# A change to a kernel

A Trainium2 kernel in raw Bass. Each change is traced through the code before it is run; then its result is given, and at the end why.

## The kernel

This version passes the check below. Parts that the changes do not touch are left out, as marked.

~~~python
from contextlib import ExitStack
import numpy as np
import concourse.bass as bass
from concourse import mybir
F32 = mybir.dt.float32
F16 = mybir.dt.float16
I32 = mybir.dt.int32
ACT = mybir.ActivationFunctionType
ALU = mybir.AluOpType
P = 128
H_SCALE = 2.0 ** 8
W_SCALE = 2.0 ** 7
G_SCALE = H_SCALE * W_SCALE
EPS = 1e-5
LO = 32
WARM = 6
GATE_I, GATE_F, GATE_G, GATE_O = range(4)
BANKS = ((GATE_I, GATE_F), (GATE_G, GATE_O))
def build_program(nc, x, src, rel, turned_x, src_by_step, step_columns, src_cols, rel_cols, dst_cols, norm_cols,
                  turned_wih, turned_whh, turned_lin, bih, bhh, bl, rgcn_w, out):
    N, C = x.shape
    E = src.shape[0]
    T = E // N
    NR = rgcn_w.shape[0]
    K = N // P
    G = 4 * C
    HN = N // 2
    UN = 4
    IT = (T - 1) // UN
    SPAN = (T - 1) // 2
    DIRECT = (1, 1 + SPAN)
    DEEP = 5
    RUNS = (SPAN - 1) // DEEP
    SLOTS = DEEP * K
    fetched = [(l, t) for l in range(2) for t in range(1, T) if t not in DIRECT]
    TILES = E // P
    BATCH = 4
    FIRST = BATCH
# ... lines 39 to 42 left out
    NM, NG, NPE = len(order), seen["G"], seen["P"]
    ET = TILES // NM
    PT = ET * NPE + FIRST
    GT = ET * NG
    MS = NM // 2
    GB = NG // 2
    NB = NR * K
    assert C == P and (T - 1) % UN == 0 and RUNS * DEEP == SPAN - 1 and TILES == PT + GT and N == G and MS + FIRST <= 2 * SLOTS
    gate_table = [nc.dram_tensor(f"gate_table{l}", (N, 2 * G), F16, kind="Internal").ap() for l in range(2)]
    msg_table = nc.dram_tensor("msg_table", (N, NR * C), F32, kind="Internal").ap()
    msg_rows = msg_table.rearrange("n (r c) -> (n r) c", c=C)
    code_table = nc.dram_tensor("code_table", (PT, P), F16, kind="Internal").ap()
    with ExitStack() as ctx:
        early = ctx.enter_context(ExitStack())
        def sb_early(name, shape, dt):
            return early.enter_context(nc.sbuf_tensor(name, shape, dt))
        def sb(name, shape, dt):
            return ctx.enter_context(nc.sbuf_tensor(name, shape, dt))
        def sem(name):
            return ctx.enter_context(nc.semaphore(name))
        def pair(name):
            return [sem(f"{name}_{h}") for h in range(2)]
        gates = ctx.enter_context(nc.psum_tensor("gates", [P, 2, 2, 2 * HN], F32))
        work = ctx.enter_context(nc.psum_tensor("work", [P, 4, 512], F32))
        gate_bank = [gates[:, b // 2, b % 2, :] for b in range(4)]
        table_bank = [[gate_bank[2], gate_bank[3], work[:, 2, :], work[:, 3, :]],
                      [work[:, 0, :], work[:, 1, :], work[:, 3, :], gate_bank[2]]]
        sum_bank = [work[:, b, 0:HN] for b in (3, 2)]
        whhT = [sb_early(f"whhT{l}", [P, G], F32) for l in range(2)]
        lin_in = sb_early("lin_in", [P, 4, C], F32)
        src0_in = sb_early("src0_in", [P, N], I32)
        src_direct = sb_early("src_direct", [P, 2, N], I32)
        src_direct16 = sb_early("src_direct16", [P, 2, N], F16)
        bias_in = sb_early("bias_in", [1, 2, 2, G], F32)
        bias_sum = sb_early("bias_sum", [1, 2, G], F32)
        early.close()
        code_onehot = sb("code_onehot", [P, 2, NB, BATCH * P], F16)
        msg_hi = sb("msg_hi", [P, MS + FIRST, C], F16)
        x_nodes = sb("x_nodes", [P, K, C], F32)
        bias_parts = sb("bias_parts", [LO + 1, 2, G], F16)
        bl1_col = sb("bl1_col", [P, 1], F32)
        bl2_row = sb("bl2_row", [1, C], F32)
        rgcn_sb = sb("rgcn_sb", [P, NR, C], F32)
        src_steps = sb("src_steps", [P, T, K], I32)
        src_edges = sb("src_edges", [P, GT], I32)
        rel_edges = sb("rel_edges", [P, GT], I32)
        msg_index = sb("msg_index", [P, GT], I32)
        src_tiles = sb("src_tiles", [PT, P], I32)
        rel_tiles = sb("rel_tiles", [PT, P], I32)
        code_tiles = sb("code_tiles", [PT, P], F16)
        dst_edges = sb("dst_edges", [P, TILES], I32)
        norm_edges = sb("norm_edges", [P, TILES], F32)
        dst_f = sb("dst_f", [P, TILES], F32)
        ident = sb("ident", [P, P], F32)
        ident_scaled = sb("ident_scaled", [P, P], F16)
        ones_row = sb("ones_row", [1, P], F32)
        ones16 = sb("ones16", [LO + 1, P], F16)
        zeros16 = sb("zeros16", [P, 512], F16)
        node_iota_i = sb("node_iota_i", [P, N], I32)
        node_iota = sb("node_iota", [P, N], F16)
        block_iota_i = sb("block_iota_i", [P, NB], I32)
        block_iota = sb("block_iota", [P, NB], F32)
        xT = sb("xT", [P, N], F32)
        wihT = [sb(f"wihT{l}", [P, G], F32) for l in range(2)]
        whh_hi = [sb(f"whh_hi{l}", [P, G], F16) for l in range(2)]
        whh_lo = [sb(f"whh_lo{l}", [P, G], F16) for l in range(2)]
        linT = sb("linT", [P, 4, C], F32)
        src0_row = sb("src0_row", [P, N], F16)
        src_onehot = sb("src_onehot", [P, 3, K, N], F16)
        table_sb = sb("table_sb", [P, K, 2, G], F16)
# ... lines 113 to 120 left out
        h_full = sb("h_full", [P, 2, HN], F32)
        h_hi = sb("h_hi", [P, 2, HN], F16)
        h_lo = sb("h_lo", [P, 2, HN], F16)
        h1T = sb("h1T", [P, N], F32)
        y = sb("y", [P, K, C], F32)
        stats = sb("stats", [P, K, 6], F32)
        mean_var = sb("mean_var", [P, K, 2], F32)
        var_eps = sb("var_eps", [P, K], F32)
        std = sb("std", [P, K], F32)
        rstd = sb("rstd", [P, K], F32)
        x2 = sb("x2", [P, K, C], F32)
        x2T = sb("x2T", [P, N], F32)
        table2_sb = sb("table2_sb", [P, K, NR * C], F32)
        table2_hi = sb("table2_hi", [P, K, NR * C], F16)
        table2_lo = sb("table2_lo", [P, K, NR * C], F16)
        edge_rows = sb("edge_rows", [P, NG, C], F32)
        msg_lo = sb("msg_lo", [P, MS + FIRST, C], F16)
        dst_onehot = [rows[:, s // 2, s % 2, :] for s in range(MS + FIRST)]
        code = sb("code", [P, (PT + BATCH) * P], F16)
        aggT = sb("aggT", [P, N], F32)
        result = sb("result", [P, K, C], F32)
        x_loaded = sem("x_loaded")
# ... lines 143 to 148 left out
        bl_loaded = sem("bl_loaded")
        rgcn_loaded = sem("rgcn_loaded")
        nodes_loaded = sem("nodes_loaded")
# ... lines 152 to 178 left out
        o_ready = pair("o_ready")
# ... lines 180 to 184 left out
        h_lo_ready = pair("h_lo_ready")
        sage_done = sem("sage_done")
        h1T_ready = sem("h1T_ready")
        ln = sem("ln")
        ln_std = sem("ln_std")
        x2_ready = sem("x2_ready")
        x2_turned = sem("x2_turned")
        x2T_ready = sem("x2T_ready")
        msg_projected = sem("msg_projected")
        msg_taken = sem("msg_taken")
        msg_stored = sem("msg_stored")
        table2_hi_ready = sem("table2_hi_ready")
        table2_lo_ready = sem("table2_lo_ready")
        edge_rows_in = [sem(f"edge_rows_in{s}") for s in range(NG)]
# ... lines 199 to 205 left out
        agg_turned = sem("agg_turned")
        result_ready = sem("result_ready")
        result_stored = sem("result_stored")
        def edge_column(i, m):
            by_pe, n = order[m]
            return bass.ds(i * NPE + (FIRST + n) if by_pe else i * NG + (PT + n), 1)
        def unscaled(by_pe, n):
            return gate_bank[n % 4][:, 0:C] if by_pe else edge_rows[:, n, :]
        def steps_done(l, t):
            return l * T + t + 1
        def store_half(engine, h):
            engine.wait_ge(result_ready, 2 * (h + 1))
            engine.dma_start(out[h * HN:(h + 1) * HN, :].rearrange("(k p) c -> p k c", p=P),
                             result[:, 2 * h:2 * (h + 1), :]).then_inc(result_stored, 16)
        block = ctx.enter_context(nc.Block())
        @block.sync
        def _(sp):
            def store_chunk(l, k):
                sp.wait_ge(table_lo, l * K + k + 1)
                sp.dma_start(gate_table[l][k * P:(k + 1) * P, :],
                             table_sb[:, k, :, :].rearrange("p a g -> p (a g)")).then_inc(table_stored, 16)
            sp.dma_start(xT[:, :], turned_x).then_inc(x_loaded, 16)
            sp.dma_start(src0_in[:, :], src_by_step[0, :].partition_broadcast(P)).then_inc(src0_loaded, 16)
            sp.dma_start(bias_in[:, 0, 0, :], bih[0].rearrange("(a g) -> a g", a=1)).then_inc(bias_loaded[0], 16)
            sp.dma_start(src_steps[:, :, :], step_columns).then_inc(src_loaded, 16)
            sp.dma_start(whhT[0][:, :], turned_whh[0]).then_inc(whh_loaded[0], 16)
            sp.dma_start(lin_in[:, :, :], turned_lin).then_inc(lin_loaded, 16)
            for e, t in enumerate(DIRECT):
                sp.dma_start(src_direct[:, e, :], src_by_step[t, :].partition_broadcast(P)
                             ).then_inc(src_direct_loaded, 16)
            sp.dma_start(wihT[1][:, :], turned_wih[1]).then_inc(wih_loaded[1], 16)
            sp.dma_start(whhT[1][:, :], turned_whh[1]).then_inc(whh_loaded[1], 16)
            sp.dma_start(bias_in[:, 1, 0, :], bih[1].rearrange("(a g) -> a g", a=1)).then_inc(bias_loaded[1], 16)
            sp.dma_start(bias_in[:, 1, 1, :], bhh[1].rearrange("(a g) -> a g", a=1)).then_inc(bias_loaded[1], 16)
            sp.dma_start(bl1_col[:, :], bl[0].rearrange("(p a) -> p a", a=1)).then_inc(bl_loaded, 16)
            sp.dma_start(bl2_row[:, :], bl[1].rearrange("(a c) -> a c", a=1)).then_inc(bl_loaded, 16)
            for k in range(K):
                store_chunk(0, k)
            sp.dma_start(rgcn_sb[:, :, :], rgcn_w.rearrange("r i o -> i r o")).then_inc(rgcn_loaded, 16)
            sp.dma_start(x_nodes[:, :, :], x.rearrange("(k p) c -> p k c", p=P)).then_inc(nodes_loaded, 16)
            for buf, a in ((src_tiles, src), (rel_tiles, rel)):
                sp.dma_start(buf[:, :], a[0:PT * P].rearrange("(t p) -> t p", p=P)).then_inc(edges_loaded, 16)
            for buf, a in ((src_edges, src_cols[:, PT:]), (rel_edges, rel_cols[:, PT:]),
                           (dst_edges, dst_cols), (norm_edges, norm_cols)):
                sp.dma_start(buf[:, :], a).then_inc(edges_loaded, 16)
            sp.wait_ge(code_computed, 1)
            sp.dma_start(code_table, code_tiles[:, :]).then_inc(code_stored, 16)
            sp.wait_ge(code_stored, 16)
            sp.wait_ge(h_full_ready[0], T // 2)
            for t in range(0, PT, BATCH):
                sp.dma_start(code[:, t * P:(t + BATCH) * P],
                             code_table[t:t + BATCH, :].rearrange("t p -> (t p)").partition_broadcast(P)
                             ).then_inc(code_loaded, 16)
            for k in range(K):
                store_chunk(1, k)
            for k in range(K):
                sp.wait_ge(msg_taken, k + 1)
                sp.dma_start(msg_table[k * P:(k + 1) * P, :], table2_sb[:, k, :]).then_inc(msg_stored, 16)
            store_half(sp, 0)
            sp.wait_ge(result_stored, 32)
        @block.gpsimd
        def _(pool):
            pool.memset(ident[:, :], 0.0).then_inc(ident_ready, 1)
            pool.wait_ge(ident_ready, 1)
            pool.affine_select(out=ident[:, :], in_=ident[:, :], compare_op=ALU.not_equal, fill=1.0, base=0,
                               pattern=[[-1, P]], channel_multiplier=1).then_inc(ident_ready, 1)
            pool.iota(node_iota_i[:, :], pattern=[[1, N]], base=0, channel_multiplier=0).then_inc(iota_ready, 1)
            pool.iota(block_iota_i[:, :], pattern=[[P, NB]], base=0, channel_multiplier=1).then_inc(iota_ready, 1)
            pool.wait_ge(iota_ready, 2)
            pool.tensor_copy(block_iota[:, :], block_iota_i[:, :]).then_inc(iota_ready, 1)
            pool.wait_ge(src_loaded, 16)
            for turn, (l, t) in enumerate(fetched):
                j = turn % DEEP
                if turn == 0 or fetched[turn - 1][0] != l:
                    pool.wait_ge(table_stored, 16 * K * (l + 1))
                if turn >= DEEP:
                    pool.wait_ge(gates1[1], steps_done(*fetched[turn - DEEP]))
                for k in range(K):
                    pool.indirect_dma_start(
                        rows[:, j * K + k, :, :].rearrange("p a g -> p (a g)"), None, gate_table[l],
                        bass.IndirectOffsetOnAxis(src_steps[:, t, k:k + 1], axis=0)
                        ).then_inc(rows_in[j * K + k], 16)
            pool.wait_ge(edge_ready, 2)
            pool.wait_ge(msg_stored, 16 * K)
            position = [m for m, (by_pe, _) in enumerate(order) if not by_pe]
            for i in range(ET):
                for n in range(NG):
                    if i > 0:
                        pool.wait_ge(msg_lo_ready, (i - 1) * NM + FIRST + position[n] + 1)
                    pool.indirect_dma_start(
                        edge_rows[:, n, :], None, msg_rows,
                        bass.IndirectOffsetOnAxis(msg_index[:, i * NG + n:i * NG + n + 1], axis=0)
                        ).then_inc(edge_rows_in[n], 16)
        @block.scalar
        def _(act):
# ... lines 301 to 303 left out
            def table_parts(l):
                if l == 1:
                    act.wait_ge(table_stored, 16 * K)
                for k in range(K):
                    act.wait_ge(projected, l * K + k + 1)
                    act.activation(table_sb[:, k, 0, :], table_bank[l][k], ACT.Copy).then_inc(table_hi, 1)
            table_parts(0)
            def tanh_of_cell(h, counted):
                act.wait_ge(c_ready[h], counted)
                act.activation(tanh_c[:, h, :], cell[:, h, :], ACT.Tanh).then_inc(tanh_ready[h], 1)
            def high_of_h(h, counted):
                act.wait_ge(h_full_ready[h], counted)
                act.activation(h_hi[:, h, :], h_full[:, h, :], ACT.Copy).then_inc(h_hi_ready[h], 1)
            def gates_i_f(h, counted, scale):
                act.wait_ge(gates0[h], counted)
                act.activation(act_if[:, h, :], gates[:, h, 0, :], ACT.Sigmoid, scale=scale).then_inc(if_ready[h], 1)
            def gate_g(h, counted, scale):
                act.wait_ge(gates1[h], counted)
                act.activation(act_g[:, h, :], gates[:, h, 1, 0:HN], ACT.Tanh, scale=scale).then_inc(g_ready[h], 1)
            def gate_o(h, scale):
                act.activation(act_o[:, h, :], gates[:, h, 1, HN:], ACT.Sigmoid, scale=scale).then_inc(o_ready[h], 1)
            for l in range(2):
                gates_i_f(0, l * T + 1, 1.0)
# ... lines 327 to 330 left out
                if l == 0:
                    act.wait_ge(lin_loaded, 16)
                    for a, scale in enumerate((1 / H_SCALE, 1.0) * 2):
                        act.activation(linT[:, a, :], lin_in[:, a, :], ACT.Copy, scale=scale).then_inc(lin_ready, 1)
                gates_i_f(1, l * T + 1, 1.0)
                gate_g(1, l * T + 1, 1.0)
# ... lines 337 to 350 left out
                        tanh_of_cell(1, now)
                def sage_relu(h):
                    act.wait_ge(sage_done, h + 1)
                    act.activation(h1T[:, h * HN:(h + 1) * HN], work[:, 2, h * HN:(h + 1) * HN], ACT.Relu,
                                   bias=bl1_col[:, :]).then_inc(h1T_ready, 1)
                if l == 0:
                    act.wait_ge(bl_loaded, 32)
                    sage_relu(0)
                    sage_relu(1)
                    table_parts(1)
            act.preload_act_table(ACT.Sqrt)
            def norm_std(which):
                act.wait_ge(ln, which * (2 * K + 4) + 2 * K + 3)
                act.activation(std[:, :], var_eps[:, :], ACT.Sqrt).then_inc(ln_std, 1)
            norm_std(0)
            for k in range(K):
                act.wait_ge(x2_turned, k + 1)
                act.activation(x2T[:, k * P:(k + 1) * P], work[:, k, 0:P], ACT.Copy).then_inc(x2T_ready, 1)
            for k in range(0, K, 2):
                act.wait_ge(msg_projected, k + 1)
                if k >= 2:
                    act.wait_ge(msg_taken, k)
                act.activation(table2_sb[:, k, :], gate_bank[k][:, 0:NR * C], ACT.Copy).then_inc(msg_taken, 1)
            for k in range(K):
                act.wait_ge(msg_taken, k + 1)
                act.activation(table2_hi[:, k, :], table2_sb[:, k, :], ACT.Copy).then_inc(table2_hi_ready, 1)
            def message_hi(slot, column, tile):
                act.activation(msg_hi[:, slot, :], unscaled(*tile), ACT.Copy,
                               scale=norm_edges[:, column]).then_inc(msg_hi_ready, 1)
            for n in range(FIRST):
                act.wait_ge(pe_gathered, n + 1)
# ... lines 382 to 397 left out
        def _(dve):
            def split_whh(l):
                dve.wait_ge(whh_loaded[l], 16)
                dve.tensor_scalar(whh_hi[l][:, :], whhT[l][:, :], W_SCALE, None,
                                  op0=ALU.mult).then_inc(whh_ready, 1)
                dve.wait_ge(whh_ready, 2 * l + 1)
                dve.scalar_tensor_tensor(whh_lo[l][:, :], whhT[l][:, :], W_SCALE, whh_hi[l][:, :],
                                         op0=ALU.mult, op1=ALU.subtract).then_inc(whh_ready, 1)
            def table_parts(l):
                for k in range(K):
                    dve.wait_ge(table_hi, l * K + k + 1)
                    dve.tensor_tensor(table_sb[:, k, 1, :], table_bank[l][k], table_sb[:, k, 0, :],
                                      ALU.subtract).then_inc(table_lo, 1)
            def split_bias(l):
                dve.wait_ge(bias_loaded[l], 32)
                dve.tensor_tensor(bias_sum[:, l, :], bias_in[:, l, 0, :], bias_in[:, l, 1, :],
                                  ALU.add).then_inc(bias_ready, 1)
                dve.wait_ge(bias_zeroed, 1)
                dve.wait_ge(bias_ready, 3 * l + 1)
                dve.tensor_copy(bias_parts[0:1, l, :], bias_sum[:, l, :]).then_inc(bias_ready, 1)
                dve.wait_ge(bias_ready, 3 * l + 2)
                dve.tensor_tensor(bias_parts[LO:LO + 1, l, :], bias_sum[:, l, :], bias_parts[0:1, l, :],
                                  ALU.subtract).then_inc(bias_ready, 1)
            dve.memset(zeros16[:, :], 0.0).then_inc(warm_ready, 1)
            dve.memset(ones16[:, :], 1.0)
            dve.memset(bias_parts[:, :, :], 0.0).then_inc(bias_zeroed, 1)
            dve.memset(ones_row[:, :], 1.0)
            split_bias(0)
            dve.wait_ge(src0_loaded, 16)
            dve.tensor_copy(src0_row[:, :], src0_in[:, :]).then_inc(src0_row_ready, 1)
            dve.wait_ge(iota_ready, 3)
            dve.wait_ge(src0_row_ready, 1)
            for b in range(K):
                dve.tensor_scalar(src_onehot[:, 0, b, :], src0_row[:, :], block_iota[:, b:b + 1], None,
                                  op0=ALU.is_equal).then_inc(src0_ready, 1)
            dve.wait_ge(ident_ready, 2)
            dve.tensor_scalar(ident_scaled[:, :], ident[:, :], G_SCALE, None, op0=ALU.mult).then_inc(ident16_ready, 1)
            table_parts(0)
            def direct_onehot(e):
                for b in range(K):
                    ins = dve.tensor_scalar(src_onehot[:, 1 + e, b, :], src_direct16[:, e, :], block_iota[:, b:b + 1],
                                            G_SCALE, op0=ALU.is_equal, op1=ALU.mult)
                ins.then_inc(direct_ready[e], 1)
# ... lines 441 to 444 left out
            def prepare_edges():
                dve.tensor_copy(node_iota[:, :], node_iota_i[:, :])
                dve.memset(code[:, PT * P:], 0.0)
                dve.wait_ge(edges_loaded, 96)
                dve.scalar_tensor_tensor(code_tiles[:, :], rel_tiles[:, :], float(N), src_tiles[:, :],
                                         op0=ALU.mult, op1=ALU.add).then_inc(code_computed, 1)
                dve.tensor_copy(dst_f[:, :], dst_edges[:, :]).then_inc(edge_ready, 1)
                dve.scalar_tensor_tensor(msg_index[:, :], src_edges[:, :], float(NR), rel_edges[:, :],
                                         op0=ALU.mult, op1=ALU.add).then_inc(edge_ready, 1)
            def build_code(edges, buffer, b):
                dve.tensor_scalar(code_onehot[:, buffer, b, :], code[:, edges], block_iota[:, b:b + 1], None,
                                  op0=ALU.is_equal).then_inc(code_onehot_ready, 1)
            def new_h(h, counted):
                dve.wait_ge(tanh_ready[h], counted)
                dve.scalar_tensor_tensor(h_full[:, h, :], act_o[:, h, :], H_SCALE, tanh_c[:, h, :],
                                         op0=ALU.mult, op1=ALU.mult).then_inc(h_full_ready[h], 1)
            def low_of_h(h, counted):
                dve.wait_ge(h_hi_ready[h], counted)
                dve.tensor_tensor(h_lo[:, h, :], h_full[:, h, :], h_hi[:, h, :], ALU.subtract
                                  ).then_inc(h_lo_ready[h], 1)
            def first_cell(h):
                dve.wait_ge(g_ready[h], l * T + 1)
                dve.tensor_tensor(cell[:, h, :], act_if[:, h, 0:HN], act_g[:, h, :], ALU.mult).then_inc(c_ready[h], 1)
            def build_codes(blocks):
                if l == 1:
                    for b in blocks:
                        build_code(slice(0, BATCH * P), 0, b)
            for l in range(2):
# ... lines 473 to 479 left out
                    split_whh(0)
                    split_bias(1)
                low_of_h(0, l * T + 1)
                build_codes(range(8, NB))
                first_cell(1)
                new_h(1, l * T + 1)
                if l == 0:
                    split_whh(1)
                    prepare_edges()
                    direct_onehot(1)
                def products(h):
                    dve.wait_ge(if_ready[h], now)
                    dve.tensor_tensor(prod_fc[:, h, :], act_if[:, h, HN:], cell[:, h, :], ALU.mult)
                    dve.wait_ge(g_ready[h], now)
                    dve.tensor_tensor(prod_ig[:, h, :], act_if[:, h, 0:HN], act_g[:, h, :], ALU.mult
                                      ).then_inc(ig_ready[h], 1)
                def new_cell(h):
                    dve.wait_ge(ig_ready[h], step)
                    dve.tensor_tensor(cell[:, h, :], prod_ig[:, h, :], prod_fc[:, h, :], ALU.add
                                      ).then_inc(c_ready[h], 1)
# ... lines 500 to 511 left out
                if l == 0:
                    table_parts(1)
            steps = [0]
            def link(ins):
                steps[0] += 1
                ins.then_inc(ln, 1)
            def layer_norm(which, summed, first, residual, dest, ready):
                for h in range(2):
                    chunks = (2 * h, 2 * h + 1)
                    dve.wait_ge(summed, first + h)
                    link(dve.tensor_tensor(y[:, 2 * h:2 * (h + 1), :], sum_bank[h].rearrange("p (k c) -> p k c", k=2),
                                           residual[:, 2 * h:2 * (h + 1), :], ALU.add))
                    dve.wait_ge(ln, steps[0])
                    for k in chunks:
                        link(dve.bn_stats(stats[:, k, :], y[:, k, :]))
                    for k in chunks:
                        dve.wait_ge(ln, steps[0] - 1)
                        link(dve.bn_aggr(mean_var[:, k, :], stats[:, k, :]))
                dve.wait_ge(ln, steps[0])
                link(dve.tensor_scalar(var_eps[:, :], mean_var[:, :, 1], EPS, None, op0=ALU.add))
                dve.wait_ge(ln_std, which + 1)
                link(dve.reciprocal(rstd[:, :], std[:, :]))
                dve.wait_ge(ln, steps[0])
                for k in range(K):
                    dve.tensor_scalar(dest[:, k, :], y[:, k, :], mean_var[:, k, 0:1], rstd[:, k:k + 1],
                                      op0=ALU.subtract, op1=ALU.mult).then_inc(ready, 1)
            dve.wait_ge(nodes_loaded, 16)
            layer_norm(0, sage_done, 3, x_nodes, x2, x2_ready)
            for k in range(1, K, 2):
                dve.wait_ge(msg_projected, k + 1)
                dve.wait_ge(msg_taken, k)
                dve.tensor_copy(table2_sb[:, k, :], gate_bank[k][:, 0:NR * C]).then_inc(msg_taken, 1)
            for k in range(K):
                dve.wait_ge(table2_hi_ready, k + 1)
                dve.tensor_tensor(table2_lo[:, k, :], table2_sb[:, k, :], table2_hi[:, k, :],
                                  ALU.subtract).then_inc(table2_lo_ready, 1)
            def onehot_of_destination(slot, column):
                dve.tensor_scalar(dst_onehot[slot], node_iota[:, :], dst_f[:, column], None,
                                  op0=ALU.is_equal).then_inc(onehot_ready, 1)
            def message_lo(slot, column, tile):
                dve.scalar_tensor_tensor(msg_lo[:, slot, :], unscaled(*tile), norm_edges[:, column],
                                         msg_hi[:, slot, :], op0=ALU.mult, op1=ALU.subtract
                                         ).then_inc(msg_lo_ready, 1)
            for n in range(FIRST):
# ... lines 556 to 566 left out
                    message_lo(m % MS, edge_column(i, m), tile)
                    half, b = m // MS, m % MS
                    if b == 0:
                        dve.wait_ge(pe_gathered, i * NPE + (half + 1) * BATCH)
                    if b < NB:
                        build_code(bass.ds(i * (NPE * P) + (half + 2) * BATCH * P, BATCH * P), half, b)
            layer_norm(1, agg_turned, 1, x2, result, result_ready)
        @block.tensor
        def _(pe):
            def add_bias(l, k, first=False, last=False):
                return pe.matmul(table_bank[l][k], ones16[:, :], bias_parts[:, l, :], start=first, stop=last,
                                 skip_group_check=True)
            def project(l, inT, k, first=False, last=False):
                return pe.matmul(table_bank[l][k], inT[:, k * P:(k + 1) * P], wihT[l][:, :], start=first, stop=last,
                                 skip_group_check=True)
            def keep_warm(bank, n):
                for _ in range(n):
                    pe.matmul(bank, zeros16[:, 0:P], zeros16[:, :], start=True, stop=True)
            pe.wait_ge(warm_ready, 1)
            keep_warm(work[:, 0, :], WARM)
            def step0_gates(l, h, blocks):
                for k in blocks:
                    for b in range(2):
                        for q, gate in enumerate(BANKS[b]):
                            for part in range(2):
                                mm = pe.matmul(gates[:, h, b, q * HN:(q + 1) * HN],
                                               table_sb[:, k, part, gate * P:(gate + 1) * P],
                                               src_onehot[:, 0, k, h * HN:(h + 1) * HN],
                                               start=(k == 0 and q == 0 and part == 0),
                                               stop=(k == K - 1 and q == 1 and part == 1), skip_group_check=True)
                        if k == K - 1:
                            mm.then_inc((gates0, gates1)[b][h], 1)
            pe.wait_ge(x_loaded, 16)
            pe.wait_ge(wih_loaded[0], 16)
            for k in range(K):
                project(0, xT, k, first=True)
                pe.wait_ge(bias_ready, 3)
                add_bias(0, k, last=True).then_inc(projected, 1)
            pe.wait_ge(src0_ready, K)
            for k in range(K):
                pe.wait_ge(table_lo, k + 1)
                step0_gates(0, 0, (k,))
            step0_gates(0, 1, range(K))
            pe.wait_ge(ident16_ready, 1)
            pe.wait_ge(whh_ready, 2)
            pe.wait_ge(lin_ready, 4)
            pe.matmul(work[:, 2, :], linT[:, 1, :], xT[:, :], start=True, stop=False, skip_group_check=True)
            for l in range(2):
                hi, lo = whh_hi[l], whh_lo[l]
                def input_part(h, b):
                    for q, gate in enumerate(BANKS[b]):
                        for k in range(2):
                            for part in range(2):
                                mm = pe.matmul(gates[:, h, b, q * HN + k * P:q * HN + (k + 1) * P],
                                               rows[:, j * K + 2 * h + k, part, gate * P:(gate + 1) * P],
                                               ident_scaled[:, :], start=(q == 0 and k == 0 and part == 0),
                                               stop=False, skip_group_check=True)
                    return mm
                def products(h, b, weights, state, last=False):
                    for q, gate in enumerate(BANKS[b]):
                        for w in weights:
                            mm = pe.matmul(gates[:, h, b, q * HN:(q + 1) * HN], w[:, gate * P:(gate + 1) * P],
                                           state[:, h, :], start=False, stop=last and q == 1,
                                           skip_group_check=True)
                    return mm
                def recurrent(h, split):
                    pe.wait_ge(h_hi_ready[h], split)
                    products(h, 0, (hi, lo), h_hi)
                    pe.wait_ge(h_lo_ready[h], split)
                    products(h, 0, (hi,), h_lo, True).then_inc(gates0[h], 1)
                    products(h, 1, (hi, lo), h_hi)
                    products(h, 1, (hi,), h_lo, True).then_inc(gates1[h], 1)
                def direct_part(e, h, b):
                    for k in range(K):
                        for q, gate in enumerate(BANKS[b]):
                            for part in range(2):
                                pe.matmul(gates[:, h, b, q * HN:(q + 1) * HN],
                                          table_sb[:, k, part, gate * P:(gate + 1) * P],
                                          src_onehot[:, 1 + e, k, h * HN:(h + 1) * HN],
                                          start=(k == 0 and q == 0 and part == 0), stop=False, skip_group_check=True)
                for e, t in enumerate(DIRECT):
                    pe.wait_ge(direct_ready[e], 1)
                    for h in range(2):
                        pe.wait_ge(if_ready[h], l * T + t)
                        direct_part(e, h, 0)
                        pe.wait_ge(o_ready[h], l * T + t)
                        direct_part(e, h, 1)
                    for h in range(2):
                        recurrent(h, l * (T - h) + t)
                    with pe.Fori(0, RUNS) as i:
                        for j in range(DEEP):
                            before = i * DEEP + (l * T + t + j + 1)
                            for h in range(2):
# ... lines 660 to 662 left out
                                input_part(h, 0)
                                pe.wait_ge(o_ready[h], before)
                                input_part(h, 1)
                            for h in range(2):
                                recurrent(h, i * DEEP + (l * (T - h) + t + j + 1))
                def sage_node_major(h):
                    pe.wait_ge(h_full_ready[h], T * (l + 1))
                    for k in range(2):
                        mm = pe.matmul(sum_bank[h][:, k * P:(k + 1) * P], h_full[:, h, k * P:(k + 1) * P],
                                       linT[:, 2, :], start=False, stop=(k == 1), skip_group_check=True)
                    mm.then_inc(sage_done, 1)
                def sage_turned(h):
                    pe.wait_ge(h_full_ready[h], T * (l + 1))
                    pe.matmul(work[:, 2, h * HN:(h + 1) * HN], linT[:, 0, :], h_full[:, h, :], start=False, stop=True,
                              skip_group_check=True).then_inc(sage_done, 1)
                if l == 0:
                    pe.wait_ge(whh_ready, 4)
                    pe.wait_ge(bias_ready, 6)
# ... lines 681 to 684 left out
                    sage_turned(0)
                    pe.wait_ge(o_ready[1], T)
                    add_bias(1, K - 1, first=True)
                    pe.wait_ge(h1T_ready, 1)
                    project(1, h1T, 0, last=True).then_inc(projected, 1)
                    sage_turned(1)
                    project(1, h1T, 1, last=True).then_inc(projected, 1)
                    pe.wait_ge(h1T_ready, 2)
                    project(1, h1T, 2, last=True).then_inc(projected, 1)
                    project(1, h1T, 3, last=True).then_inc(projected, 1)
                    for k in range(K):
                        pe.wait_ge(table_lo, K + k + 1)
                        step0_gates(1, 0, (k,))
                    step0_gates(1, 1, range(K))
                    pe.wait_ge(bl_loaded, 32)
                    for k in range(K):
                        o = sum_bank[k // 2][:, k % 2 * P:(k % 2 + 1) * P]
                        pe.matmul(o, h1T[:, k * P:(k + 1) * P], linT[:, 3, :], start=(k % 2 == 0), stop=False,
                                  skip_group_check=True)
                        pe.matmul(o, ones_row[:, :], bl2_row[:, :], start=False, stop=False,
                                  skip_group_check=True)
                else:
                    keep_warm(work[:, 0, :], WARM)
                    sage_node_major(0)
                    keep_warm(work[:, 0, :], 2)
                    sage_node_major(1)
                    keep_warm(work[:, 0, :], 10)
            for k in range(K):
                pe.wait_ge(x2_ready, k + 1)
                pe.transpose(work[:, k, 0:P], x2[:, k, :], ident[:, :]).then_inc(x2_turned, 1)
            pe.wait_ge(rgcn_loaded, 16)
            for k in range(K):
                pe.wait_ge(x2T_ready, k + 1)
                pe.matmul(gate_bank[k][:, 0:NR * C], x2T[:, k * P:(k + 1) * P],
                          rgcn_sb[:, :, :].rearrange("p r c -> p (r c)"), start=True, stop=True).then_inc(msg_projected, 1)
            pe.sem_inc(msg_free, MS)
            pe.matmul(work[:, 1, :], zeros16[:, 0:P], zeros16[:, :], start=True, stop=False, skip_group_check=True)
            keep_warm(work[:, 0, :], 2 * WARM)
            pe.wait_ge(table2_lo_ready, K)
            def gather(buffer, n):
                for b in range(NB):
                    r, k = divmod(b, K)
                    for part, table in enumerate((table2_hi, table2_lo)):
                        mm = pe.matmul(gate_bank[n % 4][:, 0:C],
                                       code_onehot[:, buffer, b, n % BATCH * P:(n % BATCH + 1) * P],
                                       table[:, k, r * C:(r + 1) * C], start=(b == 0 and part == 0),
                                       stop=(b == NB - 1 and part == 1))
                mm.then_inc(pe_gathered, 1)
            def add_message(slot, hi_count, lo_count):
                pe.wait_ge(onehot_ready, hi_count)
                pe.wait_ge(msg_hi_ready, hi_count)
                pe.matmul(work[:, 1, :], msg_hi[:, slot, :], dst_onehot[slot], start=False, stop=False,
                          skip_group_check=True)
                pe.wait_ge(msg_lo_ready, lo_count)
                pe.matmul(work[:, 1, :], msg_lo[:, slot, :], dst_onehot[slot], start=False, stop=False,
                          skip_group_check=True).then_inc(msg_free, 1)
            pe.wait_ge(code_onehot_ready, NB)
            for n in range(FIRST - 1):
# ... lines 743 to 755 left out
            for h in range(2):
                pe.wait_ge(aggT_ready, h + 1)
                for k in range(2):
                    mm = pe.transpose(sum_bank[h][:, k * P:(k + 1) * P], aggT[:, h * HN + k * P:h * HN + (k + 1) * P],
                                      ident[:, :])
                mm.then_inc(agg_turned, 1)
_LSTM = ["wih", "whh", "bih", "bhh", "wl", "bl", "wr"]
_INS = (["x", "src", "dst", "edge_type_3", "edge_weight"]
# ... lines 764 to 777 left out
def kernel(**inputs):
# ... lines 779 to 782 left out
    for name in _INS:
        a = np.ascontiguousarray(inputs[name])
        arrays[f"in_{name}"] = a
        aps[name] = nc.dram_tensor(f"in_{name}", a.shape, mybir.dt.from_np(a.dtype), kind="ExternalInput").ap()
    out = nc.dram_tensor("out", inputs["x"].shape, F32, kind="ExternalOutput").ap()
    laid = lay_out(arrays)
    for name, a in laid.items():
        arrays[name] = a
        aps[name] = nc.dram_tensor(name, a.shape, mybir.dt.from_np(a.dtype), kind="ExternalInput").ap()
    both = {w: [aps[f"L0_gnn_conv{l}_{w}"] for l in (1, 2)] for w in ("bih", "bhh", "bl")}
# ... lines 793 to 799 left out
~~~

## The check

Each version is built for the chip and then run in the instruction-level simulator with its race detector on. The run must end, and the outputs must be finite and agree with the reference within bounds. A version can fail by a data race, a semaphore race, a deadlock, NaN or inf, wrong values, a read of memory that it has not written, or a refusal by the build. The simulator fills memory that was never written with NaN and refuses most reads of bytes that still belong to an earlier tile.

## Change 1, to the kernel above

~~~diff
--- before.py
+++ after.py
@@ -68,6 +68,7 @@
         table_bank = [[gate_bank[2], gate_bank[3], work[:, 2, :], work[:, 3, :]],
                       [work[:, 0, :], work[:, 1, :], work[:, 3, :], gate_bank[2]]]
         sum_bank = [work[:, b, 0:HN] for b in (3, 2)]
+        turned_bank = [work[:, b, 0:HN] for b in (1, 0)]
         whhT = [sb_early(f"whhT{l}", [P, G], F32) for l in range(2)]
         lin_in = sb_early("lin_in", [P, 4, C], F32)
         src0_in = sb_early("src0_in", [P, N], I32)
@@ -81,7 +82,8 @@
         x_nodes = sb("x_nodes", [P, K, C], F32)
         bias_parts = sb("bias_parts", [LO + 1, 2, G], F16)
         bl1_col = sb("bl1_col", [P, 1], F32)
-        bl2_row = sb("bl2_row", [1, C], F32)
+        bl2_col = sb("bl2_col", [P, 1], F32)
+        bl2_rows = sb("bl2_rows", [P, C], F32)
         rgcn_sb = sb("rgcn_sb", [P, NR, C], F32)
         src_steps = sb("src_steps", [P, T, K], I32)
         src_edges = sb("src_edges", [P, GT], I32)
@@ -95,7 +97,7 @@
         dst_f = sb("dst_f", [P, TILES], F32)
         ident = sb("ident", [P, P], F32)
         ident_scaled = sb("ident_scaled", [P, P], F16)
-        ones_row = sb("ones_row", [1, P], F32)
+        mean_of_rows = sb("mean_of_rows", [P, P], F32)
         ones16 = sb("ones16", [LO + 1, P], F16)
         zeros16 = sb("zeros16", [P, 512], F16)
         node_iota_i = sb("node_iota_i", [P, N], I32)
@@ -103,6 +105,8 @@
         block_iota_i = sb("block_iota_i", [P, NB], I32)
         block_iota = sb("block_iota", [P, NB], F32)
         xT = sb("xT", [P, N], F32)
+        xT_biased = sb("xT_biased", [P, N], F32)
+        rgcn_centred = sb("rgcn_centred", [P, NR * C], F32)
         wihT = [sb(f"wihT{l}", [P, G], F32) for l in range(2)]
         whh_hi = [sb(f"whh_hi{l}", [P, G], F16) for l in range(2)]
         whh_lo = [sb(f"whh_lo{l}", [P, G], F16) for l in range(2)]
@@ -129,7 +133,7 @@
         std = sb("std", [P, K], F32)
         rstd = sb("rstd", [P, K], F32)
         x2 = sb("x2", [P, K, C], F32)
-        x2T = sb("x2T", [P, N], F32)
+        yT = sb("yT", [P, N], F32)
         table2_sb = sb("table2_sb", [P, K, NR * C], F32)
         table2_hi = sb("table2_hi", [P, K, NR * C], F16)
         table2_lo = sb("table2_lo", [P, K, NR * C], F16)
@@ -188,8 +192,11 @@
         ln = sem("ln")
         ln_std = sem("ln_std")
         x2_ready = sem("x2_ready")
-        x2_turned = sem("x2_turned")
-        x2T_ready = sem("x2T_ready")
+        residual_ready = sem("residual_ready")
+        mean_ready = sem("mean_ready")
+        centred_ready = sem("centred_ready")
+        turned_sum_done = sem("turned_sum_done")
+        yT_ready = sem("yT_ready")
         msg_projected = sem("msg_projected")
         msg_taken = sem("msg_taken")
         msg_stored = sem("msg_stored")
@@ -230,6 +237,7 @@
             sp.dma_start(src_steps[:, :, :], step_columns).then_inc(src_loaded, 16)
             sp.dma_start(whhT[0][:, :], turned_whh[0]).then_inc(whh_loaded[0], 16)
             sp.dma_start(lin_in[:, :, :], turned_lin).then_inc(lin_loaded, 16)
+            sp.dma_start(rgcn_sb[:, :, :], rgcn_w.rearrange("r i o -> i r o")).then_inc(rgcn_loaded, 16)
             for e, t in enumerate(DIRECT):
                 sp.dma_start(src_direct[:, e, :], src_by_step[t, :].partition_broadcast(P)
                              ).then_inc(src_direct_loaded, 16)
@@ -238,10 +246,10 @@
             sp.dma_start(bias_in[:, 1, 0, :], bih[1].rearrange("(a g) -> a g", a=1)).then_inc(bias_loaded[1], 16)
             sp.dma_start(bias_in[:, 1, 1, :], bhh[1].rearrange("(a g) -> a g", a=1)).then_inc(bias_loaded[1], 16)
             sp.dma_start(bl1_col[:, :], bl[0].rearrange("(p a) -> p a", a=1)).then_inc(bl_loaded, 16)
-            sp.dma_start(bl2_row[:, :], bl[1].rearrange("(a c) -> a c", a=1)).then_inc(bl_loaded, 16)
+            sp.dma_start(bl2_col[:, :], bl[1].rearrange("(p a) -> p a", a=1)).then_inc(bl_loaded, 16)
+            sp.dma_start(bl2_rows[:, :], bl[1].partition_broadcast(P)).then_inc(bl_loaded, 16)
             for k in range(K):
                 store_chunk(0, k)
-            sp.dma_start(rgcn_sb[:, :, :], rgcn_w.rearrange("r i o -> i r o")).then_inc(rgcn_loaded, 16)
             sp.dma_start(x_nodes[:, :, :], x.rearrange("(k p) c -> p k c", p=P)).then_inc(nodes_loaded, 16)
             for buf, a in ((src_tiles, src), (rel_tiles, rel)):
                 sp.dma_start(buf[:, :], a[0:PT * P].rearrange("(t p) -> t p", p=P)).then_inc(edges_loaded, 16)
@@ -354,7 +362,7 @@
                     act.activation(h1T[:, h * HN:(h + 1) * HN], work[:, 2, h * HN:(h + 1) * HN], ACT.Relu,
                                    bias=bl1_col[:, :]).then_inc(h1T_ready, 1)
                 if l == 0:
-                    act.wait_ge(bl_loaded, 32)
+                    act.wait_ge(bl_loaded, 48)
                     sage_relu(0)
                     sage_relu(1)
                     table_parts(1)
@@ -362,15 +370,17 @@
             def norm_std(which):
                 act.wait_ge(ln, which * (2 * K + 4) + 2 * K + 3)
                 act.activation(std[:, :], var_eps[:, :], ACT.Sqrt).then_inc(ln_std, 1)
+            for h in range(2):
+                act.wait_ge(turned_sum_done, h + 1)
+                act.activation(yT[:, h * HN:(h + 1) * HN], turned_bank[h], ACT.Copy).then_inc(yT_ready, 1)
             norm_std(0)
-            for k in range(K):
-                act.wait_ge(x2_turned, k + 1)
-                act.activation(x2T[:, k * P:(k + 1) * P], work[:, k, 0:P], ACT.Copy).then_inc(x2T_ready, 1)
+            act.wait_ge(ln, 2 * K + 4)
             for k in range(0, K, 2):
                 act.wait_ge(msg_projected, k + 1)
                 if k >= 2:
                     act.wait_ge(msg_taken, k)
-                act.activation(table2_sb[:, k, :], gate_bank[k][:, 0:NR * C], ACT.Copy).then_inc(msg_taken, 1)
+                act.activation(table2_sb[:, k, :], gate_bank[k][:, 0:NR * C], ACT.Copy, scale=rstd[:, k:k + 1]
+                               ).then_inc(msg_taken, 1)
             for k in range(K):
                 act.wait_ge(msg_taken, k + 1)
                 act.activation(table2_hi[:, k, :], table2_sb[:, k, :], ACT.Copy).then_inc(table2_hi_ready, 1)
@@ -421,7 +431,7 @@
             dve.memset(zeros16[:, :], 0.0).then_inc(warm_ready, 1)
             dve.memset(ones16[:, :], 1.0)
             dve.memset(bias_parts[:, :, :], 0.0).then_inc(bias_zeroed, 1)
-            dve.memset(ones_row[:, :], 1.0)
+            dve.memset(mean_of_rows[:, :], 1.0 / P)
             split_bias(0)
             dve.wait_ge(src0_loaded, 16)
             dve.tensor_copy(src0_row[:, :], src0_in[:, :]).then_inc(src0_row_ready, 1)
@@ -454,6 +464,18 @@
             def build_code(edges, buffer, b):
                 dve.tensor_scalar(code_onehot[:, buffer, b, :], code[:, edges], block_iota[:, b:b + 1], None,
                                   op0=ALU.is_equal).then_inc(code_onehot_ready, 1)
+            def add_bias_to_residual():
+                dve.wait_ge(bl_loaded, 48)
+                dve.wait_ge(x_loaded, 16)
+                dve.wait_ge(nodes_loaded, 16)
+                dve.tensor_scalar(xT_biased[:, :], xT[:, :], bl2_col[:, :], None, op0=ALU.add).then_inc(residual_ready, 1)
+                for k in range(K):
+                    dve.tensor_tensor(x_nodes[:, k, :], x_nodes[:, k, :], bl2_rows[:, :], ALU.add
+                                      ).then_inc(residual_ready, 1)
+            def centre_weights():
+                dve.wait_ge(mean_ready, 1)
+                dve.tensor_tensor(rgcn_centred[:, :], rgcn_sb[:, :, :].rearrange("p r c -> p (r c)"),
+                                  work[:, 0, 0:NR * C], ALU.subtract).then_inc(centred_ready, 1)
             def new_h(h, counted):
                 dve.wait_ge(tanh_ready[h], counted)
                 dve.scalar_tensor_tensor(h_full[:, h, :], act_o[:, h, :], H_SCALE, tanh_c[:, h, :],
@@ -483,6 +505,9 @@
                 build_codes(range(8, NB))
                 first_cell(1)
                 new_h(1, l * T + 1)
+                if l == 0:
+                    add_bias_to_residual()
+                    centre_weights()
                 if l == 0:
                     split_whh(1)
                     prepare_edges()
@@ -515,7 +540,7 @@
             def link(ins):
                 steps[0] += 1
                 ins.then_inc(ln, 1)
-            def layer_norm(which, summed, first, residual, dest, ready):
+            def statistics(which, summed, first, residual):
                 for h in range(2):
                     chunks = (2 * h, 2 * h + 1)
                     dve.wait_ge(summed, first + h)
@@ -532,19 +557,22 @@
                 dve.wait_ge(ln_std, which + 1)
                 link(dve.reciprocal(rstd[:, :], std[:, :]))
                 dve.wait_ge(ln, steps[0])
+            def normalise(dest, ready):
                 for k in range(K):
                     dve.tensor_scalar(dest[:, k, :], y[:, k, :], mean_var[:, k, 0:1], rstd[:, k:k + 1],
                                       op0=ALU.subtract, op1=ALU.mult).then_inc(ready, 1)
-            dve.wait_ge(nodes_loaded, 16)
-            layer_norm(0, sage_done, 3, x_nodes, x2, x2_ready)
+            dve.wait_ge(residual_ready, K + 1)
+            statistics(0, sage_done, 3, x_nodes)
             for k in range(1, K, 2):
                 dve.wait_ge(msg_projected, k + 1)
                 dve.wait_ge(msg_taken, k)
-                dve.tensor_copy(table2_sb[:, k, :], gate_bank[k][:, 0:NR * C]).then_inc(msg_taken, 1)
+                dve.tensor_scalar(table2_sb[:, k, :], gate_bank[k][:, 0:NR * C], rstd[:, k:k + 1], None,
+                                  op0=ALU.mult).then_inc(msg_taken, 1)
             for k in range(K):
                 dve.wait_ge(table2_hi_ready, k + 1)
                 dve.tensor_tensor(table2_lo[:, k, :], table2_sb[:, k, :], table2_hi[:, k, :],
                                   ALU.subtract).then_inc(table2_lo_ready, 1)
+            normalise(x2, x2_ready)
             def onehot_of_destination(slot, column):
                 dve.tensor_scalar(dst_onehot[slot], node_iota[:, :], dst_f[:, column], None,
                                   op0=ALU.is_equal).then_inc(onehot_ready, 1)
@@ -570,7 +598,9 @@
                         dve.wait_ge(pe_gathered, i * NPE + (half + 1) * BATCH)
                     if b < NB:
                         build_code(bass.ds(i * (NPE * P) + (half + 2) * BATCH * P, BATCH * P), half, b)
-            layer_norm(1, agg_turned, 1, x2, result, result_ready)
+            dve.wait_ge(x2_ready, K)
+            statistics(1, agg_turned, 1, x2)
+            normalise(result, result_ready)
         @block.tensor
         def _(pe):
             def add_bias(l, k, first=False, last=False):
@@ -608,6 +638,9 @@
                 step0_gates(0, 0, (k,))
             step0_gates(0, 1, range(K))
             pe.wait_ge(ident16_ready, 1)
+            pe.wait_ge(rgcn_loaded, 16)
+            pe.matmul(work[:, 0, 0:NR * C], mean_of_rows[:, :], rgcn_sb[:, :, :].rearrange("p r c -> p (r c)"),
+                      start=True, stop=True).then_inc(mean_ready, 1)
             pe.wait_ge(whh_ready, 2)
             pe.wait_ge(lin_ready, 4)
             pe.matmul(work[:, 2, :], linT[:, 1, :], xT[:, :], start=True, stop=False, skip_group_check=True)
@@ -671,6 +704,8 @@
                         mm = pe.matmul(sum_bank[h][:, k * P:(k + 1) * P], h_full[:, h, k * P:(k + 1) * P],
                                        linT[:, 2, :], start=False, stop=(k == 1), skip_group_check=True)
                     mm.then_inc(sage_done, 1)
+                    pe.matmul(turned_bank[h], linT[:, 2, :], h_full[:, h, :], start=False, stop=True,
+                              skip_group_check=True).then_inc(turned_sum_done, 1)
                 def sage_turned(h):
                     pe.wait_ge(h_full_ready[h], T * (l + 1))
                     pe.matmul(work[:, 2, h * HN:(h + 1) * HN], linT[:, 0, :], h_full[:, h, :], start=False, stop=True,
@@ -696,27 +731,27 @@
                         pe.wait_ge(table_lo, K + k + 1)
                         step0_gates(1, 0, (k,))
                     step0_gates(1, 1, range(K))
-                    pe.wait_ge(bl_loaded, 32)
                     for k in range(K):
-                        o = sum_bank[k // 2][:, k % 2 * P:(k % 2 + 1) * P]
-                        pe.matmul(o, h1T[:, k * P:(k + 1) * P], linT[:, 3, :], start=(k % 2 == 0), stop=False,
+                        pe.matmul(sum_bank[k // 2][:, k % 2 * P:(k % 2 + 1) * P], h1T[:, k * P:(k + 1) * P], linT[:, 3, :],
+                                  start=(k % 2 == 0), stop=False, skip_group_check=True)
+                    pe.wait_ge(residual_ready, 1)
+                    for h in range(2):
+                        pe.matmul(turned_bank[h], linT[:, 3, :], h1T[:, h * HN:(h + 1) * HN], start=True, stop=False,
                                   skip_group_check=True)
-                        pe.matmul(o, ones_row[:, :], bl2_row[:, :], start=False, stop=False,
+                        pe.matmul(turned_bank[h], ident[:, :], xT_biased[:, h * HN:(h + 1) * HN], start=False, stop=False,
                                   skip_group_check=True)
                 else:
-                    keep_warm(work[:, 0, :], WARM)
+                    pe.wait_ge(o_ready[0], T * (l + 1))
+                    keep_warm(gate_bank[0], WARM - 3)
                     sage_node_major(0)
-                    keep_warm(work[:, 0, :], 2)
+                    keep_warm(gate_bank[0], 1)
                     sage_node_major(1)
-                    keep_warm(work[:, 0, :], 10)
+                    keep_warm(gate_bank[3], 2)
+            pe.wait_ge(centred_ready, 1)
             for k in range(K):
-                pe.wait_ge(x2_ready, k + 1)
-                pe.transpose(work[:, k, 0:P], x2[:, k, :], ident[:, :]).then_inc(x2_turned, 1)
-            pe.wait_ge(rgcn_loaded, 16)
-            for k in range(K):
-                pe.wait_ge(x2T_ready, k + 1)
-                pe.matmul(gate_bank[k][:, 0:NR * C], x2T[:, k * P:(k + 1) * P],
-                          rgcn_sb[:, :, :].rearrange("p r c -> p (r c)"), start=True, stop=True).then_inc(msg_projected, 1)
+                pe.wait_ge(yT_ready, k // 2 + 1)
+                pe.matmul(gate_bank[k][:, 0:NR * C], yT[:, k * P:(k + 1) * P], rgcn_centred[:, :], start=True, stop=True
+                          ).then_inc(msg_projected, 1)
             pe.sem_inc(msg_free, MS)
             pe.matmul(work[:, 1, :], zeros16[:, 0:P], zeros16[:, :], start=True, stop=False, skip_group_check=True)
             keep_warm(work[:, 0, :], 2 * WARM)
~~~

### Trace

1. Hunks in order.
 - `turned_bank` names `work` banks 1 and 0, columns 0:256.
 - `bl2_row` becomes `bl2_col` and `bl2_rows`; `ones_row` becomes `mean_of_rows`; `xT_biased` and `rgcn_centred` are new; `x2T` becomes `yT`.
 - Semaphores: `x2_turned` and `x2T_ready` go; `residual_ready`, `mean_ready`, `centred_ready`, `turned_sum_done`, `yT_ready` come.
 - Sync: the `rgcn_sb` load moves up; `bl_loaded` now totals 48.
 - ACT: waits 48; copies `turned_bank` to `yT`; waits `ln` 2K+4; scales table rows by `rstd`.
 - DVE: `mean_of_rows` memset, `add_bias_to_residual`, `centre_weights`, layer norm split into `statistics` and `normalise`, `rstd` scaling, `normalise(x2)` later.
 - PE: mean matmul into `work[:, 0]`; turned sums in banks 1 and 0; warm-ups moved to `gate_bank[0]` and `[3]`; `x2` transposes removed; projections read `yT` and `rgcn_centred`.

2. Is the algebra right? K = 4, since N == G = 4·128 = 512; HN = 256. The old table was ((y − mean)·rstd) @ W. As mean is y·1/128, this equals rstd·(y @ (W − column mean of W)). The matmul with all entries 1/128 gives each output row the mean of `rgcn_sb` over partition i. `centre_weights` subtracts it. The rows of `gate_bank[k]` are nodes, so `rstd[:, k:k + 1]` is the right per-partition scale.

3. Does `yT` equal y transposed? `linT[:, 3, :]` as stationary with `h1T` gives the transpose of the node-major product, and `linT[:, 2, :]` with `h_full` likewise, with 1/H_SCALE at index 2. `ident` with `xT_biased` adds x transposed plus bl2 by channel. On the node-major side `x_nodes` receives `bl2_rows`, so the removed `ones_row` matmul is replaced. `lay_out` is partly left out, but `xT` already served as x transposed in `project`. The two forms agree.

4. Who writes the new operands before their reads? `mean_of_rows` is set before `split_bias(0)` on DVE; PE has waited `bias_ready` 3 and `ident16_ready` 1, both later DVE work. The Trainium skill's VectorE and PSUM pages state that the DVE queue is strict FIFO and the next operation starts after the flush. `rgcn_sb`: PE waits `rgcn_loaded` 16, then increments `mean_ready`, on which DVE waits. `xT_biased`: the first increment of `residual_ready`, and PE waits for 1. `x_nodes`: `statistics` waits K+1 = 5, which is 1 + 4. `bl2_*`: wait 48 = three DMAs, the full count. The early buffers total 24,576 bytes; `rgcn_sb` lies beyond `code_onehot` and `msg_hi`, and its relative place has not shifted toward them.

5. Can the early waits deadlock? DVE at `add_bias_to_residual` waits on `nodes_loaded`, whose DMA sits behind `store_chunk(0, k)`, needing `table_lo` 1..4. `table_parts(0)` on DVE ran earlier. `mean_ready` comes from PE after `step0_gates(0, 1, ...)`, `ident16_ready` and the waitless `rgcn` load. PE's next wait, `whh_ready` 2, is met by `split_whh(0)`, which precedes on DVE. No cycle is found here.

6. Does PE overwrite `work[:, 0]` while `centre_weights` reads it? `table_bank[1][0]` is that bank. `table_bank[0]` does not use it. PE's layer-1 bias there follows `pe.wait_ge(whh_ready, 4)`; lines 681 to 684, which start it, are left out but stand after that wait. Counts 3 and 4 come from `split_whh(1)`, which DVE issues after `centre_weights`. The read is finished, and the bank is not shared at that moment.

7. Turned groups opening at the end of layer 0: bank 1 was `table_bank[1][1]`, bank 0 `table_bank[1][0]`. PE has waited `table_lo` up to K+4 = 8, so DVE has read all four, each after ACT through `table_hi`. Each bank gets one `start=True` (h = 0 for bank 1, h = 1 for bank 0) and then `start=False`. By the Trainium skill's PSUM page a start clears the whole bank's bits, so another start in between would lose the sum. The layer-1 printed code starts only in gate banks, and the `work[:, 0]` warm-ups became `gate_bank`; `sum_bank` is banks 3 and 2. The partial sums survive. Lines 660 to 662 are left out.

8. Warm-ups in gate banks. `o_ready[0]` at 2T: the count is T per layer, as `pe.wait_ge(o_ready[1], T)` and `l * T + t` show, so it is reachable. `gate_bank[0]` is `gates[:, 0, 0]`, read by `gates_i_f(0)`. The ACT step order, lines 337 to 350, is left out; but final h needs the cell, hence if, and the direct code waits if before o. For the last step o after if on ACT is not printed. The later keep-warm and the projection follow `h_full_ready[0]` 2T, which needs `act_if`. `gate_bank[3]` comes after `h_full_ready[1]` 2T, needing `act_g` and `act_o`, its only readers. Their groups ended with `stop` on q == 1, and the old projection already started unskipped groups there.

9. ACT reads `work[:, 1]` after `turned_sum_done` 1 while PE may write bank 2 and then bank 0; DVE reads bank 3 then 2. For h = 1, ACT reads bank 0, after which PE works in gate banks. The zero start on `work[:, 1]` and the 12 warm-ups on `work[:, 0]` follow the `yT_ready` 2 wait at k = 2 and 3. No engine pair meets in a bank.

10. `ln` counts: per half 1 + 2 + 2 = 5, two halves 10, `var_eps` 11, reciprocal 12. ACT waits 11 for `std` and 12 for `rstd`; 2K+3 and 2K+4 agree. Table rows: ACT 0, DVE 1, ACT 2, DVE 3; `msg_taken` passes 1, 2, 3, 4, and each waits on its predecessor. ACT does not need `x2` now, so `normalise` after the low parts cannot stall its table rows. `ACT.Copy` with an SBUF scale column matches `message_hi`; the DVE form has one PSUM input.

11. Does `statistics(1)` destroy values still needed? `x2_ready` K is waited before `y`, `mean_var` or `rstd` is rewritten. ACT's reads of `rstd` for k = 0 and 2 precede `msg_taken` 3, awaited by DVE. Gather's writes of the gate banks follow `table2_lo_ready` 4, hence all reads.

12. SBUF growth is about 3.6 KB per partition: 2048 for `xT_biased`, 4·NR·C for `rgcn_centred`, and a small column. T, NG and left-out buffers keep the total from being formed.

13. Nothing traced fails. The riskiest new access is the long-lived sum in banks 1 and 0, guarded by `pe.wait_ge(table_lo, K + k + 1)` at its start and `pe.wait_ge(yT_ready, k // 2 + 1)` at its end. Remaining doubt lies in the unseen ACT order and the space total. The forecast is a pass.

Verdict before the run: it passes the check (chance of passing: 86 in 100).

### Result

The version passed the check. It also gave the right result on a Trainium2 chip.

## Why change 1 passed

A near version failed with a data race:

~~~text
PsumBankConflict: PSUM bank conflict (core 0): PE WRITE(work) and the earlier Activation READ(work) both use PSUM bank 5, partitions 0-31, and nothing orders them: the earlier instruction is Activation instruction #675 and engine PE is only synchronized with Activation instructions through #674.
Prior Instruction I-1514 : ACT Activation wait:S[turned_sum_done]>=1 out=[dt.float32@yT_set:[[512, 128], [1, 256]]] in=[dt.float32@work_set+512:[[2048, 128], [1, 256]], 0, 1, 0] func=ActivationFunctionType.Copy  update:S[yT_ready]++1
[cut]
~~~

From that version to this one (the hunks that bear on the fault; 4 others are left out):

~~~diff
--- before.py
+++ after.py
@@ -69,4 +69,5 @@
                       [work[:, 0, :], work[:, 1, :], work[:, 3, :], gate_bank[2]]]
         sum_bank = [work[:, b, 0:HN] for b in (3, 2)]
+        turned_bank = [work[:, b, 0:HN] for b in (1, 0)]
         whhT = [sb_early(f"whhT{l}", [P, G], F32) for l in range(2)]
         lin_in = sb_early("lin_in", [P, 4, C], F32)
@@ -372,5 +373,5 @@
             for h in range(2):
                 act.wait_ge(turned_sum_done, h + 1)
-                act.activation(yT[:, h * HN:(h + 1) * HN], work[:, 1, h * HN:(h + 1) * HN], ACT.Copy).then_inc(yT_ready, 1)
+                act.activation(yT[:, h * HN:(h + 1) * HN], turned_bank[h], ACT.Copy).then_inc(yT_ready, 1)
             norm_std(0)
             act.wait_ge(ln, 2 * K + 4)
@@ -702,5 +705,5 @@
                                        linT[:, 2, :], start=False, stop=(k == 1), skip_group_check=True)
                     mm.then_inc(sage_done, 1)
-                    pe.matmul(work[:, 1, h * HN:(h + 1) * HN], linT[:, 2, :], h_full[:, h, :], start=False, stop=(h == 1),
+                    pe.matmul(turned_bank[h], linT[:, 2, :], h_full[:, h, :], start=False, stop=True,
                               skip_group_check=True).then_inc(turned_sum_done, 1)
                 def sage_turned(h):
@@ -732,16 +735,17 @@
                         pe.matmul(sum_bank[k // 2][:, k % 2 * P:(k % 2 + 1) * P], h1T[:, k * P:(k + 1) * P], linT[:, 3, :],
                                   start=(k % 2 == 0), stop=False, skip_group_check=True)
-                    pe.matmul(work[:, 1, :], linT[:, 3, :], h1T[:, :], start=True, stop=False, skip_group_check=True)
                     pe.wait_ge(residual_ready, 1)
-                    pe.matmul(work[:, 1, :], ident[:, :], xT_biased[:, :], start=False, stop=False, skip_group_check=True)
-                    pe.wait_ge(rgcn_loaded, 16)
-                    pe.matmul(work[:, 0, 0:NR * C], mean_of_rows[:, :], rgcn_sb[:, :, :].rearrange("p r c -> p (r c)"),
-                              start=True, stop=True).then_inc(mean_ready, 1)
+                    for h in range(2):
+                        pe.matmul(turned_bank[h], linT[:, 3, :], h1T[:, h * HN:(h + 1) * HN], start=True, stop=False,
+                                  skip_group_check=True)
+                        pe.matmul(turned_bank[h], ident[:, :], xT_biased[:, h * HN:(h + 1) * HN], start=False, stop=False,
+                                  skip_group_check=True)
                 else:
-                    keep_warm(work[:, 0, :], WARM)
+                    pe.wait_ge(o_ready[0], T * (l + 1))
+                    keep_warm(gate_bank[0], WARM - 3)
                     sage_node_major(0)
-                    keep_warm(work[:, 0, :], 2)
+                    keep_warm(gate_bank[0], 1)
                     sage_node_major(1)
-                    keep_warm(work[:, 0, :], 10)
+                    keep_warm(gate_bank[3], 2)
             pe.wait_ge(centred_ready, 1)
             for k in range(K):
~~~

The easiest break was the overlap in `sage_node_major`: PE goes straight on to half 1 while ACT still copies half 0 to `yT`. `turned_bank = [work[:, b, 0:HN] for b in (1, 0)]` keeps it right. ACT reads bank 1 of `work` for half 0, and PE's next turned sum goes to bank 0. PE reuses bank 1 only after `pe.wait_ge(yT_ready, k // 2 + 1)` has reached 2.

The near version put both halves in `work[:, 1, :]`. Its message names the ACT copy to `yT` with wait `turned_sum_done>=1`, which is half 0, reading `work_set+512`, PSUM bank 5 (bank 1 of `work`, behind the four gate banks). PE is synchronized with ACT only through #674, while that copy is #675. The PE instruction is cut off; likely it is the half-1 turned matmul, which waits only on `h_full_ready[1]`. The columns are disjoint, but the bank is shared.

The deciding rule stands in the message and in the Trainium skill's PSUM page: two engines must be ordered by bank and quadrant, not by address. Giving each half its own bank also lets each use its own `start=True`, which clears a whole bank's bits.

The trace in hindsight. The forecast was right. Step 9 decided it: it puts ACT in bank 1 while PE moves to banks 2 and 0, and closes the reuse with `yT_ready` 2.

Step 8 is false in "its only readers": `gate_bank[3]` is also `table_bank[0][1]`, read by both `table_parts(0)`, and is read again later for `table2_sb` and through `unscaled`. None of those meets the warm-up.

Step 8 rests on the left-out ACT order, step 7 on lines 660 to 662, and step 12's "about 3.6 KB" guesses NR = 3. Step 4's early-buffer total of 24,576 bytes recounts, but the values of `NB` and `MS`, which size `code_onehot` and `msg_hi` in front of `rgcn_sb`, are not printed. Step 4 also overstates the flush: a next DVE operation that is not held starts earlier, and the flush is no data-visibility fence. Here the increments that PE awaits are attached to DVE operations later than the `mean_of_rows` memset and fire when those complete, which covers the memset too. The pass settles the space and ACT-order doubts for this build, and the chip gave the right result.

To carry over. When a change lets one engine copy out half of a PSUM result while PE computes the other half, check that the halves lie in different banks, or that a wait orders them; disjoint columns of one bank do not suffice.
